# A change to a kernel

A Trainium2 kernel in raw Bass. Each change is traced through the code before it is run; then its result is given, and at the end why.

## The inputs

From the reference program:

~~~python
kernel_name = 'mk_hybrid_d1_jaxref_r4_9d0803'
~~~

The reference program's inputs, by name, type and shape:

~~~text
L0_attn_a_x: float32 [2, 2048, 256]
L0_attn_a_Wq: float32 [256, 256]
L0_attn_a_bq: float32 [256]
L0_attn_a_Wk: float32 [256, 64]
L0_attn_a_bk: float32 [64]
L0_attn_a_Wv: float32 [256, 64]
L0_attn_a_bv: float32 [64]
L0_attn_a_Wo: float32 [256, 256]
L0_attn_a_bo: float32 [256]
L0_attn_b_Wq: float32 [256, 256]
L0_attn_b_Wk: float32 [256, 256]
L0_attn_b_Wv: float32 [256, 256]
L0_attn_b_Wo: float32 [256, 256]
L0_attn_b_Wg1: float32 [256, 16]
L0_attn_b_Wg2: float32 [16, 256]
L0_attn_b_ln_w: float32 [256]
L0_attn_b_ln_b: float32 [256]
L0_ffn_cn_w1: float32 [256, 256]
L0_ffn_cn_b1: float32 [256]
L0_ffn_cn_w2: float32 [256, 128]
L0_ffn_cn_b2: float32 [128]
L0_ffn_cn_w3: float32 [128, 64]
L0_ffn_cn_b3: float32 [64]
L0_ffn_cn_w4: float32 [64, 1]
L0_ffn_cn_b4: float32 [1]
L0_ffn_gc_w1: float32 [256, 128]
L0_ffn_gc_b1: float32 [128]
L0_ffn_gc_w2: float32 [128, 64]
L0_ffn_gc_b2: float32 [64]
L0_ffn_gc_w3: float32 [64, 1]
L0_ffn_gc_b3: float32 [1]
L0_ffn_adaptive_range: float32 [1]
~~~

## The kernel

This version passes the check below. Parts that the changes do not touch are left out, as marked.

~~~python
from contextlib import ExitStack
import numpy as np
import concourse.bass as bass
from concourse import mybir
F32 = mybir.dt.float32
BF16 = mybir.dt.bfloat16
ACT = mybir.ActivationFunctionType
ALU = mybir.AluOpType
AX_X = mybir.AxisListType.X
P = 128
BATCH, SEQ, DIM = 2, 2048, 256
TOKENS = BATCH * SEQ
KT = DIM // P
CH = 512
NCH = TOKENS // CH
HEADS, KV_HEADS, HD = 16, 4, 16
GROUP = HEADS // KV_HEADS
KVD = KV_HEADS * HD
EPS = 1e-5
CPG = SEQ // CH
NKV = BATCH * KV_HEADS
STEPS = NKV * CPG
KTILES = SEQ // P
UNITS = KTILES * GROUP
QT = CH // P
KC = SEQ // CH
MAXU = GROUP * QT * KC
REDUCED = MAXU + 1
SWAPS = (MAXU // 2, MAXU // 2 + 2)
EARLY = (STEPS - KV_HEADS) * GROUP
HALF = P // 2
JP = GROUP // 2
COARSE = 4 * HD
# ... lines 34 to 40 stand in the diff
CYCLES = 3
FN = CYCLES * NCH
AHEAD = 16
NEG = 2 * GROUP * QT
S_BANK, S_RING = 3, 4
GLOBAL_AT = (3, 8)
PAIRS = ((0, 0), (0, 1), (0, 2), (1, 0), (1, 1), (0, 3), (2, 0), (1, 2), (1, 3), (2, 1), (2, 2), (2, 3))
ORDER = tuple((pair[0], 2 * pair[1] + o) if pair else None for pair in PAIRS for o in range(2))
SLOTS = len(ORDER)
LAST = (CYCLES - 1) * NCH + 1
TAIL = BATCH * CPG // 2
TILES = TOKENS // P
TPB = SEQ // P
HPK = P // HD
def hybrid_block(nc, x, wq, bq, wk, bk, wv, bv, wo, bo, lq, lk, lv, lo, g1, g2, ln_w, ln_b,
                 c1, d1, c2, d2, c3, d3, c4, d4, e1, f1, e2, f2, e3, f3, ar,
                 ident_in, cos_in, sin_in, causal_in, head_in, diag_in, sign_in, out):
    with ExitStack() as ctx:
        def sb(name, shape, dt=F32):
            return ctx.enter_context(nc.sbuf_tensor(name, shape, dt))
        def sem(name):
            return ctx.enter_context(nc.semaphore(name))
        q_scr = nc.dram_tensor("q_scr", [STEPS, GROUP, 3, HD, CH], BF16, kind="Internal").ap()
        k_scr = nc.dram_tensor("k_scr", [NKV, 3, HD, SEQ], BF16, kind="Internal").ap()
        z_scr = nc.dram_tensor("z_scr", [2, CYCLES - 1, TOKENS], F32, kind="Internal").ap()
        o_scr = nc.dram_tensor("o_scr", [STEPS, GROUP, 32, CH], F32, kind="Internal").ap()
        inv_scr = nc.dram_tensor("inv_scr", [STEPS * GROUP, CH], F32, kind="Internal").ap()
        ps = ctx.enter_context(nc.psum_tensor("ps", [P, 8, CH], F32))
        X = sb("X", [P, TILES, DIM])
        YT = sb("YT", [P, KT, TOKENS])
        ident = sb("ident", [P, P])
        wq_s = sb("wq_s", [P, KT, DIM])
        wkk_s = sb("wkk_s", [P, KT, 2 * KVD])
        wv_s = sb("wv_s", [P, KT, KVD])
        wo_s = sb("wo_s", [P, KT, DIM])
        bv_s = sb("bv_s", [P, KVD])
        c1_s = sb("c1_s", [P, KT, DIM])
        c2_s = sb("c2_s", [P, KT, P])
        c3_s = sb("c3_s", [P, 64])
        c4_s = sb("c4_s", [P, P])
        e1_s = sb("e1_s", [P, KT, P])
        e2_s = sb("e2_s", [P, 64])
        e3_s = sb("e3_s", [64, P])
        last_c = sb("last_c", [P, 2])
        lqk_s = sb("lqk_s", [P, KT, 2 * DIM])
        lvg_s = sb("lvg_s", [P, KT, 2 * DIM])
        g1_t = sb("g1_t", [HD, KT, P])
        bo_s = sb("bo_s", [P, DIM])
        lo_s = sb("lo_s", [P, KT, DIM])
        g1_s = sb("g1_s", [P, KT, HD])
        g2_s = sb("g2_s", [HD, DIM])
        cos_s = sb("cos_s", [P, TPB, HD // 2])
        sin_s = sb("sin_s", [P, TPB, HD // 2])
        causal = sb("causal", [P, P])
        head = sb("head", [P, HPK])
        ct_s = sb("ct_s", [P, KT, DIM])
        w4_s = sb("w4_s", [P, 2])
        diag = sb("diag", [P, HEADS, HD])
        bias = sb("bias", [P, 20])
        BQ, BK, BO, D1, D2, D3, D4, F1, F2, F3, AR, LW, LB, SG = 0, 2, 3, 5, 7, 8, 9, 10, 11, 12, 13, 14, 16, 18
        half_b = sb("half_b", [P, 2])
        coup = sb("coup", [P, 4])
        def col(v):
            return v.rearrange("(p a) -> p a", a=1)
        def tiled(w):
            return w.rearrange("(k p) n -> p k n", p=P)
        first_weights = [
            (wq_s[:], tiled(wq)),
            (wkk_s[:, :, 0:KVD], tiled(wk)), (wkk_s[:, :, KVD:2 * KVD], tiled(wk)), (wv_s[:], tiled(wv)),
            (bias[:, BQ:BQ + 1], col(bq[0:P])), (bias[:, BQ + 1:BQ + 2], col(bq[P:2 * P])),
            (bias[0:KVD, BK:BK + 1], col(bk)), (bias[KVD:P, BK:BK + 1], col(bk)),
# ... lines 112 to 156 left out
        vals = sb("vals", [P, NKV, KTILES, 32])
# ... lines 158 to 172 left out
        at = [0]
# ... lines 174 to 189 left out
        def qkf(c):
            return qkf_a[:, c % 2] if c < CPG else qkf_b[c % 2]
        def part(c, pt):
            return (part_a, part_b)[c // 2 % 2][:, c % 2, pt]
        at[0] = 0
        kb, qb = take(2, SEQ, dt=BF16), take(2, JP, CH, dt=BF16)
        kc, qc = take(2, SEQ, dt=BF16), take(2, JP, CH, dt=BF16)
        vst = take(2, KTILES, 32)
        at[0] = max(at[0], projections_end, WORK - 2 * SEQ)
        ka, qa = take(2, SEQ, dt=BF16), take(2, JP, CH, dt=BF16)
        def prob(u):
            return YT[:, u % 8 // CPG, u % CPG * CH:(u % CPG + 1) * CH]
        at[0] = WORK - 2 * SEQ
        a_in, a_inv = take(2, KT, CH), take(2, KT, CH)
        at[0] = 0
        th, h1, h2, h3 = take(NCH, CH), take(2, KT, CH), take(4, CH), take(2, CH)
        cs, tw = take(4, CH), take(2, KT, CH)
        first = [vals[:].rearrange("p a b d -> p (a b d)"),
                 part_b[:].rearrange("p a b c n -> p (a b c n)")[:, 0:2 * CPG * KT * CH].bitcast(F32)]
        first = [f.rearrange("p (c k n) -> p c k n", c=CPG, k=KT) for f in first]
        turned_x = [o_sb[:].rearrange("p a n -> p (a n)"), qkf_last[:, 0:2].rearrange("p a n -> p (a n)")]
        turned_x = [u.rearrange("p (t q n) -> p t q n", t=4, q=4) for u in turned_x]
        def summed(c):
            return first[c // CPG][:, c % CPG]
        at[0] = 0
# ... lines 215 to 233 left out
        names = """id_ld w0_ld w_ld consts cols c_dve c_tw n_bn n_mv n_ve n_rs n_sm n_sh n_sp n_xn n_t n_y n_bo
            p_mm p_act p_res p_mid p_low p_val v_ones kb_ones a_mm a_max
            nm_hi nm_low nm_t m_ld qk_mm exp_ok pv_mm o_ev v_st den_ld den_inv inv_st o_norm o_mm
# ... lines 237 to 240 left out
        S = {n: sem(n) for n in names}
        (id_ld, w0_ld, w_ld, consts, cols, c_dve, c_tw, n_bn, n_mv, n_ve, n_rs, n_sm, n_sh, n_sp, n_xn, n_t, n_y, n_bo,
         p_mm, p_act, p_res, p_mid, p_low, p_val, v_ones, kb_ones, a_mm, a_max,
         nm_hi, nm_low, nm_t, m_ld, qk_mm, exp_ok, pv_mm, o_ev, v_st, den_ld, den_inv, inv_st, o_norm, o_mm,
# ... lines 245 to 250 left out
        p_st, k_st = ([[sem(f"{n}{pt}{p}") for p in range(4)] for pt in range(3)] for n in ("p_st", "k_st"))
        x_ld = [sem(f"x_ld{c}") for c in range(NCH)]
# ... lines 253 to 255 left out
        def kv_of(s):
            return s // (CPG * KV_HEADS) * KV_HEADS + s % KV_HEADS
# ... lines 258 to 266 left out
        def turn_bank(st, c, kt):
            if st == 0 and c > FREE:
# ... lines 269 to 272 left out
        def qk_bank(c, n):
            return n if c < FREE else 3 + n
        def value_bank(c):
            return 3 if c < FREE else 6
        def buffer_of(c):
            return c % CPG
        def stored(eng, pt, c):
            if c >= 0:
                eng.wait_ge(p_st[pt][buffer_of(c)], STORED * (c // CPG + 1))
                eng.wait_ge(k_st[pt][buffer_of(c)], 16 * (c // CPG + 1))
# ... lines 283 to 321 left out
        def wait(eng, s, value):
            if not isinstance(value, int) or value > 0:
                eng.wait_ge(s, value)
        block = ctx.enter_context(nc.Block())
        @block.sync
        def _(sp):
# ... lines 328 to 330 left out
            for c in range(NCH):
                sp.dma_start(X[:, tiles(c), :], xr[c]).then_inc(x_ld[c], 16)
# ... lines 333 to 335 left out
            def load_queries(q_dst, p, s, done):
                for g in range(2):
                    for r in range(2):
                        row = g * HALF + r * FINE
                        for jp in range(JP):
                            sp.dma_start(q_dst[row:row + FINE, p, jp],
                                         q_scr[s, 2 * jp + g, 0:2].rearrange("r d n -> (r d) n")).then_inc(done[p], 16)
            def load_keys(k_dst, p, s, done):
                for g in range(2):
                    for r in range(2):
                        row = g * HALF + r * FINE
                        for part_row in (row, row + HD):
                            sp.dma_start(k_dst[part_row:part_row + HD, p], k_scr[kv_of(s), r]).then_inc(done[p], 16)
# ... lines 349 to 351 left out
            def load_fine(p, s, done):
                for g in range(2):
                    for r, (q_part, k_part) in enumerate(((0, 2), (2, 0))):
                        row = g * HALF + r * HD
                        sp.dma_start(qc[row:row + HD, p],
                                     q_scr[s, g:GROUP:2, q_part].rearrange("j d n -> d j n")).then_inc(done[p], 16)
                        sp.dma_start(kc[row:row + HD, p], k_scr[kv_of(s), k_part]).then_inc(done[p], 16)
# ... lines 359 to 361 left out
            def load_negated(p):
                for g in range(2):
                    for b in range(QT):
                        row, of = g * HALF + FINE, 32 * b + g * NEG // 2
                        sp.dma_start(qc[row:row + 2, p].rearrange("p j (t n) -> p (j t) n", n=P)[:, :, 32 * b:32 * b + 32],
                                     negt[of:of + NEG // 2, :]).then_inc(m_ld, 16)
            def store(c, pt, done):
                b, c4 = c // CPG, c % CPG
                sp.wait_ge(done, (3 if pt == 0 else 1) * (c + 1))
                sp.dma_start(k_scr[b * KV_HEADS:(b + 1) * KV_HEADS, pt, :, ch(c4)],
                             part(c, pt)[0:64, 2, :]).then_inc(k_st[pt][buffer_of(c)], 16)
                for kt in range(KT):
                    s = c * KV_HEADS + 2 * kt
                    sp.dma_start(q_scr[s:s + 2, :, pt].rearrange("g j d n -> (g j) d n"),
                                 part(c, pt)[:, kt, :]).then_inc(p_st[pt][buffer_of(c)], 16)
            for c in range(NCH):
# ... lines 378 to 382 left out
                store(c, 2, p_low)
                if c in (1, 2):
                    for pt in range(2):
                        stored(sp, pt, 0)
                    load_queries(qa, c - 1, c - 1, qa_ld)
                if c == CPG - 1:
                    for pt in range(2):
                        for c4 in range(CPG):
                            sp.wait_ge(k_st[pt][c4], 16)
                    load_keys(ka, 0, 0, qa_ld)
                if c == CPG:
                    load_keys(ka, 1, 1, qa_ld)
                if c == CPG + 1:
                    for pt in range(3):
                        for c4 in range(2, CPG + 2):
                            stored(sp, pt, c4)
                    for s in (0, 1):
                        load_scores(s, s)
            for pt in range(3):
                for c in (NCH - 2, NCH - 1):
                    stored(sp, pt, c)
# ... lines 404 to 488 left out
        def _(pe):
            mm = pe.matmul
            def turn_rows(st, c, kt):
                g = st * NCH + c
                if st == 0:
                    wait(pe, n_y, 2 * c + kt if c > FREE else 2 * (c - 2) + kt + 1)
# ... lines 495 to 507 left out
            def project_heads(c, n, kt):
                if kt == 0:
                    if n == 0:
                        pe.wait_ge(n_y, 2 * (c + 1))
                    if c == FREE:
# ... lines 513 to 529 left out
            for c in range(FREE):
# ... lines 531 to 536 left out
                if c + 2 <= FREE:
                    turn_chunk(0, c + 2)
            def max_mm(i, p, x):
# ... lines 540 to 542 left out
                    pe.wait_ge(qa_ld[p], LOADED_MAX * (i + 1))
                wait(pe, a_max, REDUCED * s + after_of[x])
                rows = slice(g * HALF, g * HALF + COARSE)
                mm(ps[:, bank_of[x], :], qa[rows, p, jp, qt * P:(qt + 1) * P], ka[rows, p, kc_ * CH:(kc_ + 1) * CH],
                   start=True, stop=True).then_inc(a_mm, 1)
            def out_projection(c):
                if c == 0:
                    pe.wait_ge(a_max, REDUCED * STEPS - 1)
                    pe.wait_ge(w_ld, 16 * len(weights))
                if c == NCH - 1:
                    pe.wait_ge(n_y, 2 * (NCH + 5))
                pe.wait_ge(o_norm, c + 1)
                for h in range(2):
                    wait(pe, o_res, c - 1 + h)
                    for t in (2 * h, 2 * h + 1):
                        for kt in range(KT):
                            m = mm(ps[:, last_bank(c, h), (t % 2) * DIM:(t % 2 + 1) * DIM], a_in[:, c % 2, kt, t * P:(t + 1) * P],
                                   wo_s[:, kt, :], start=kt == 0, stop=kt == KT - 1)
                m.then_inc(o_mm, 1)
            def sums(s, p, t):
                pe.wait_ge(exp_ok, UNITS * s + GROUP * (t + 1))
                if t == 0:
                    pe.wait_ge(v_st, s + 1)
                    wait(pe, o_ev, s)
                for j in range(GROUP):
                    m = mm(ps[32 * j:32 * j + 32, 7, :], vst[:, p, t, :], prob(GROUP * t + j),
                           start=t == 0, stop=t == KTILES - 1)
                m.then_inc(pv_mm, 1)
            def step(i, p, ahead, before=True):
                s = 2 * i + p
                def maxima(*those):
                    for x in those:
                        x += AHEAD
                        if x < MAXU and ahead >= 1:
                            max_mm(i + p, 1 - p, x)
                        if x >= MAXU and ahead >= 2:
                            max_mm(i + 1, p, x - MAXU)
                def scores(t, jp):
                    u = GROUP * t + 2 * jp
                    for g in range(2):
                        rows = slice(g * HALF, g * HALF + COARSE)
                        wait(pe, exp_ok, UNITS * s + u + g + 1 - S_RING)
                        mm(ps[:, S_BANK + (u + g) % S_RING, :], kb[rows, p, t * P:(t + 1) * P], qb[rows, p, jp, :],
                           start=True, stop=False)
                    if u == 0:
                        pe.wait_ge(m_ld, 16 * 2 * QT * (s + 1))
                    for g in range(2):
                        rows = slice(g * HALF, g * HALF + FINE_M)
                        mm(ps[:, S_BANK + (u + g) % S_RING, :], kc[rows, p, t * P:(t + 1) * P], qc[rows, p, jp, :],
                           start=False, stop=True).then_inc(qk_mm, 1)
                pe.wait_ge(qb_ld[p], LOADED * (i + 1))
                for t in range(KTILES):
                    maxima(4 * t, 4 * t + 1)
                    scores(t, 0)
                    scores(t, 1)
                    maxima(4 * t + 2, 4 * t + 3)
                    if ahead == 0 and t % 2 == 1 and t >= 3:
                        out_projection(t // 2 - 1)
                    if t >= 1:
                        sums(s, p, t - 1)
                    elif before:
                        sums(s - 1, 1 - p, KTILES - 1)
            def first_maxima(*those):
                for x in those:
                    max_mm(0, 0, x)
            pe.wait_ge(p_act, 3 * FREE)
            for c in range(FREE, NCH):
                x = BLOCK * (c - FREE)
                for n in range(3):
                    for kt in range(KT):
                        first_maxima(x, x + 1)
# ... lines 614 to 629 stand in the diff
            pe.wait_ge(p_act, 3 * NCH)
            pe.wait_ge(p_val, NCH)
            pe.wait_ge(kb_ones, 2)
            step(0, 0, 2, before=False)
            step(0, 1, 2)
            with pe.Fori(1, STEPS // 2 - 1) as i:
                step(i, 0, 2)
                step(i, 1, 2)
            step(STEPS // 2 - 1, 0, 1)
            step(STEPS // 2 - 1, 1, 0)
            sums(STEPS - 1, 1, KTILES - 1)
            pe.wait_ge(exp_ok, UNITS * STEPS)
            pe.wait_ge(cols, 2)
            pe.wait_ge(o_ev, STEPS)
            def feed_forward(k):
                base, pairs = k * FN, k * FN // 2
                def global_net(layer, b):
                    done = 6 * k + 3 * b + layer
                    wait(pe, f_ga, done)
                    if layer == 0:
                        pe.wait_ge(f_sum, 2 * k + b + 1)
                        for kt in range(KT):
                            m = mm(ps[:, 7, 0:1], e1_s[:, kt, :], gm[:, kt, b:b + 1], start=kt == 0, stop=kt == KT - 1)
                    if layer == 1:
                        m = mm(ps[0:64, 7, 0:1], e2_s[:], gh1[:, b:b + 1], start=True, stop=True)
                    if layer == 2:
                        m = mm(ps[:, 7, 0:1], e3_s[:], gh2[0:64, b:b + 1], start=True, stop=True)
                    m.then_inc(f_g, 1)
                def gate_turn():
                    pe.wait_ge(f_ga, 3)
                    for kt in range(KT):
                        m = pe.transpose(ps[0:HD, 7, kt * P:(kt + 1) * P], g1_s[:, kt, :], ident[:])
                    m.then_inc(w_gt, 1)
                def gate_product():
                    pe.wait_ge(w_ge, 1)
                    for kt in range(KT):
                        m = mm(ps[:, 7, kt * DIM:(kt + 1) * DIM], g1_t[:, kt, :], g2_s[:], start=True, stop=True)
                    m.then_inc(w_gm, 1)
                def first(n):
                    y, c = ORDER[n]
                    b_ = first_bank(n)
                    if y == 0:
                        pe.wait_ge(n_y, 2 * ((2 * k + 1) * NCH + c + 1))
                        w = c1_s
                    else:
                        pe.wait_ge(c_tw, 2)
                        pe.wait_ge(n_y, 2 * (2 * k + 2) * NCH)
                        w = ct_s
                    if b_ == 0:
                        wait(pe, f_as, k * NCH + begun(n))
                    wait(pe, f_d, k * NCH + middles(n - 1))
                    for mt in range(KT):
                        for kt in range(KT):
                            m = mm(ps[:, b_ + mt, :], w[:, kt, mt * P:(mt + 1) * P], YT[:, kt, ch(c)],
                                   start=kt == 0, stop=kt == KT - 1)
                    m.then_inc(f_h1, 1)
                def second(n):
                    pe.wait_ge(f_a1, base + n + 1)
                    wait(pe, f_a2, base + n)
                    for kt in range(KT):
                        m = mm(ps[:, 2, :], c2_s[:, kt, :], h1[:, n % 2, kt, :], start=kt == 0, stop=kt == KT - 1)
                    m.then_inc(f_h2, 1)
                def third(n):
                    pe.wait_ge(f_a2, base + n + 2)
                    wait(pe, f_th, k * 2 * NCH + firsts(n))
                    wait(pe, f_ze, (k * NCH + ended(n)) // 2)
                    for o in range(2):
                        m = mm(ps[64 * o:64 * o + 64, 3, :], c3_s[:], h2[:, (n + o) % 4, :], start=True, stop=True)
                    m.then_inc(f_h3, 1)
                def fourth(n):
                    pe.wait_ge(f_a3, pairs + n // 2 + 1)
# ... lines 701 to 876 left out
        def _(act):
# ... lines 878 to 884 left out
            def high(c, n):
                act.wait_ge(p_mm, 4 * c + n + 1)
                if n == 0:
                    if c not in (CPG, CPG + 1):
                        wait(act, p_low, c - 1)
                    stored(act, 0, c - CPG)
# ... lines 891 to 893 left out
            def middle(c):
                act.wait_ge(p_res, c + 1)
                stored(act, 1, c - CPG)
# ... lines 897 to 899 left out
            for c in range(FREE):
# ... lines 901 to 905 left out
                if c + 2 <= FREE:
                    put_rows(0, c + 2)
            for c in range(FREE, NCH):
# ... lines 909 to 913 left out
            def collect(s, i, p):
                act.wait_ge(pv_mm, KTILES * (s + 1))
                wait(act, o_st[p], 16 * i)
                act.copy(o_sb[:, p, :], ps[:, 7, :]).then_inc(o_ev, 1)
            def step(i, p, before=True):
                s = 2 * i + p
                for t in range(KTILES):
                    for j in range(GROUP):
                        u = GROUP * t + j
                        act.wait_ge(qk_mm, UNITS * s + u + 1)
                        if j == 0:
                            wait(act, pv_mm, KTILES * s + t - 1)
                        fn(prob(u), ps[:, S_BANK + u % S_RING, :], ACT.Exp, scale=HD ** -0.5).then_inc(exp_ok, 1)
                    if t == 0 and before:
                        collect(s - 1, i - 1 + p, 1 - p)
            step(0, 0, before=False)
# ... lines 930 to 943 left out
            def feed_forward(k):
# ... lines 945 to 992 left out
                def coupled(n):
                    y, c = ORDER[n]
                    b, i = c // CPG, updates(n)
# ... lines 996 to 1092 left out
            def values_gate(n, p):
                act.wait_ge(l_vg, n + 1)
                wait(act, l_s, n - 1)
                values = ps[:, 1, 0:DIM].rearrange("p (k i a d) -> p k i a d", k=KT, a=2, d=HD)
                for kt in range(KT):
                    m = fn(v_heads(p, kt), values[:, kt], ACT.Copy, scale=0.5)
# ... lines 1099 to 1145 left out
        def _(dve):
# ... lines 1147 to 1153 left out
            dve.memset(vals[:, :, :, HD:32], 1.0).then_inc(v_ones, 1)
            def moments_of(st, c):
                g = st * NCH + c
                wait(dve, n_mv, g - 1)
                for t in range(4):
                    m = dve.bn_stats(bn6[:, c % 2, t], X[:, 4 * c + t, :])
                m.then_inc(n_bn, 1)
                dve.wait_ge(n_bn, g + 1)
                wait(dve, n_rs, g - NCH + 1)
                if st >= 2:
                    dve.wait_ge(n_sh, g - 2 * NCH + 1)
                for t in range(4):
                    m = dve.bn_aggr(moments[:, c, t], bn6[:, c % 2, t])
                m.then_inc(n_mv, 1)
            def scaled(st, c):
                g = st * NCH + c
                dve.wait_ge(n_rs, g + 1)
                wait(dve, n_t, 2 * (g - 1))
                for t in range(4):
                    m = dve.tensor_scalar(xn[:, c % 2, t], X[:, 4 * c + t, :], moments[:, c, t, 0:1], root4[:, c, t:t + 1],
                                          ALU.subtract, ALU.mult)
                m.then_inc(n_xn, 1)
# ... lines 1176 to 1178 left out
            def batch_sum(k, b):
                dve.wait_ge(f_csum, k * NCH + CPG * (b + 1))
                dve.tensor_reduce(gm[:, :, b:b + 1], gmc[:, :, CPG * b:CPG * (b + 1)], AX_X, ALU.add).then_inc(f_sum, 1)
            def batch_coupling(k, b):
                dve.wait_ge(f_ga, 6 * k + 3 * b + 3)
                dve.tensor_scalar(cb[:, b:b + 1], gth[:, b:b + 1], coup[:, 3:4], coup[:, 2:3], ALU.mult, ALU.add).then_inc(f_cb, 1)
                dve.wait_ge(f_cb, 2 * k + b + 1)
            def put_values(c):
                b = c // CPG
                dve.wait_ge(p_mm, 4 * (c + 1))
                dve.tensor_tensor(vals[:, b * KV_HEADS:(b + 1) * KV_HEADS, 4 * (c % CPG):4 * (c % CPG) + 4, 0:HD]
                                  .rearrange("p g t d -> p t g d"),
                                  ps[:, value_bank(c), 0:4 * KVD].rearrange("p (t g d) -> p t g d", t=4, g=KV_HEADS),
                                  bv_s[:].rearrange("p (a g d) -> p a g d", a=1, g=KV_HEADS).broadcast_to((P, 4, KV_HEADS, HD)),
                                  ALU.add).then_inc(p_val, 1)
            def residue(c):
                dve.wait_ge(p_act, 3 * (c + 1))
                dve.tensor_tensor(qkf(c), qkf(c), part(c, 0), ALU.subtract).then_inc(p_res, 1)
            def low(c):
                dve.wait_ge(p_mid, c + 1)
                stored(dve, 2, c - CPG)
                dve.tensor_tensor(part(c, 2), qkf(c), part(c, 1), ALU.subtract).then_inc(p_low, 1)
            dve.wait_ge(v_ones, 1)
            for c in range(2):
                dve.wait_ge(x_ld[c], 16)
                moments_of(0, c)
            for c in range(2):
                scaled(0, c)
            dve.wait_ge(x_ld[2], 16)
            moments_of(0, 2)
            dve.wait_ge(w0_ld, 16 * len(first_weights))
            for c in range(FREE):
                scaled(0, c + 2)
                if c + 3 < NCH:
                    dve.wait_ge(x_ld[c + 3], 16)
                    moments_of(0, c + 3)
                residue(c)
                put_values(c)
                low(c)
            def constants():
                dve.wait_ge(w_ld, 16 * len(weights))
                dve.tensor_scalar(ct_s[:, 0, :], c1_s[:, 1, :], bias[:, SG:SG + 1], -1.0, ALU.mult, ALU.mult).then_inc(c_tw, 1)
                dve.tensor_scalar(ct_s[:, 1, :], c1_s[:, 0, :], bias[:, SG:SG + 1], None, ALU.mult).then_inc(c_tw, 1)
                dve.tensor_copy(w4_s[0:64, 0:1], last_c[0:64, 0:1])
                dve.tensor_copy(w4_s[64:P, 1:2], last_c[64:P, 0:1])
                dve.tensor_copy(c4_s[:], last_c[:, 0:1].broadcast_to((P, P))).then_inc(cols, 1)
                dve.tensor_copy(e3_s[:], last_c[0:64, 1:2].broadcast_to((64, P))).then_inc(cols, 2)
                dve.tensor_scalar(half_b[:, 0:1], bias[:, D4:D4 + 1], 0.5, None, ALU.mult)
                dve.tensor_scalar(half_b[:, 1:2], bias[:, F3:F3 + 1], 0.5, None, ALU.mult).then_inc(c_dve, 1)
                dve.memset(coup[:, 2:3], 0.1)
                dve.tensor_scalar(coup[:, 1:2], bias[:, AR:AR + 1], 0.3, None, ALU.mult)
                dve.tensor_scalar(coup[:, 3:4], bias[:, AR:AR + 1], 0.7, None, ALU.mult).then_inc(c_dve, 1)
            def row_maxima(s, p):
                dve.wait_ge(a_max, REDUCED * (s + 1) - 1)
                dve.tensor_reduce(mxq[:], mx[:, p].rearrange("p (a b) -> p a b", b=KC), AX_X, ALU.max).then_inc(a_max, 1)
            def negated_high(s, last=False):
                dve.wait_ge(a_max, REDUCED * (s + 1) + (0 if last else 1))
                wait(dve, nm_t, s)
                dve.tensor_scalar(negq[:].rearrange("p (g r a) -> p g r a", g=2, r=2)[:, :, 0, :],
                                  mxq[:].rearrange("p (g a) -> p g a", g=2), -1.0, None, ALU.mult).then_inc(nm_hi, 1)
            def negated_low(s):
                dve.wait_ge(nm_hi, s + 1)
                parts = negq[:].rearrange("p (g r a) -> p g r a", g=2, r=2)
                dve.scalar_tensor_tensor(out=parts[:, :, 1, :], in0=mxq[:].rearrange("p (g a) -> p g a", g=2), scalar=-1.0,
                                         in1=parts[:, :, 0, :], op0=ALU.mult, op1=ALU.subtract).then_inc(nm_low, 1)
            def negated_turn(s):
                dve.wait_ge(nm_low, s + 1)
                wait(dve, m_ld, 16 * 2 * QT * s)
                dve.transpose(negt[:], negq[:]).then_inc(nm_t, 1)
            def maxima(s, p, before=True):
                for x in range(MAXU):
# ... lines 1250 to 1257 stand in the diff
                        if x == 1:
                            negated_high(s - 1)
                        if x == 2:
                            negated_low(s - 1)
# ... lines 1262 to 1267 stand in the diff
            with dve.Fori(2, STEPS // 2) as i:
                maxima(2 * i, 0)
                maxima(2 * i + 1, 1)
            row_maxima(STEPS - 1, 1)
            negated_high(STEPS - 1, last=True)
            negated_low(STEPS - 1)
            negated_turn(STEPS - 1)
            constants()
            dve.wait_ge(den_ld, 16)
            dve.reciprocal(den[0:EARLY], den[0:EARLY]).then_inc(den_inv, 1)
            def normalised(c):
                dve.wait_ge(o_ld[c % 2], 16 * 2 * KT * (c // 2 + 1))
                dve.tensor_tensor(a_in[:, c % 2], a_in[:, c % 2], a_inv[:, c % 2], ALU.mult).then_inc(o_norm, 1)
            def add_attention(c):
                dve.wait_ge(o_mm, c + 1)
                for h in range(2):
                    own = slice(4 * c + 2 * h, 4 * c + 2 * h + 2)
                    m = dve.tensor_tensor(X[:, own, :], ps[:, last_bank(c, h), :].rearrange("p (t n) -> p t n", t=2), X[:, own, :],
                                          ALU.add)
                m.then_inc(o_res, 1)
                dve.wait_ge(o_res, c + 1)
            def last_inverses():
                dve.wait_ge(den_ld, 32)
                dve.reciprocal(den_last[:], den_last[:]).then_inc(den_inv, 1)
            dve.wait_ge(n_bo, NCH)
            for c in range(NCH - 1):
                normalised(c)
                if c >= 1:
                    add_attention(c - 1)
                    moments_of(1, c - 1)
                if 2 <= c < 4:
                    scaled(1, c - 2)
            add_attention(NCH - 2)
            moments_of(1, NCH - 2)
            scaled(1, 2)
            chunk_sum(0, 0)
            last_inverses()
            scaled(1, 3)
            chunk_sum(0, 1)
            scaled(1, 4)
            normalised(NCH - 1)
            chunk_sum(0, 2)
            scaled(1, 5)
            chunk_sum(0, 3)
            batch_sum(0, 0)
            add_attention(NCH - 1)
            moments_of(1, 7)
            scaled(1, 6)
            chunk_sum(0, 4)
            scaled(1, 7)
            def feed_forward(k):
                base = k * FN
                def update(n):
                    y, c = ORDER[n]
                    p, done = updates(n) % 2, k * 2 * NCH + updates(n + 1)
                    by = cs[:, updates(n) % 4, :].rearrange("p (a n) -> p a n", a=1).broadcast_to((P, KT, CH))
                    own, at_ = YT[:, :, ch(c)], first_bank(n)
                    dve.wait_ge(f_cs, done)
                    if y == 1:
                        dve.wait_ge(f_h1, k * 2 * NCH + firsts(n + 1))
                        dve.tensor_tensor(own, by, summed(c), ALU.mult)
                        dve.tensor_tensor(tw[:, p], ps[:, at_:at_ + KT, :], by, ALU.mult).then_inc(f_tw, 1)
                    else:
                        dve.tensor_tensor(tw[:, p], own, by, ALU.mult).then_inc(f_tw, 1)
                    dve.wait_ge(f_tw, done)
                    dve.tensor_tensor(summed(c), summed(c), tw[:, p], ALU.add).then_inc(f_up, 1)
                    if y == 1:
                        dve.tensor_tensor(own, ps[:, at_:at_ + KT, :], own, ALU.subtract).then_inc(f_d, 1)
                def last_coupling(q):
                    b, own, done = q // 2, slice(2 * q, 2 * q + 2), k * NCH // 2 + q + 1
# ... lines 1338 to 1364 left out
                for n in range(LAST):
                    if is_update(n):
                        update(n)
                    if n == CPG + 2:
# ... lines 1369 to 1379 left out
                if k == 0:
                    moments_of(2, 0)
# ... lines 1382 to 1385 left out
                if k == 0:
                    moments_of(2, 1)
                joined(2)
                last_coupling(2)
                if k == 0:
                    moments_of(2, 2)
                joined(3)
                if k == 0:
                    moments_of(2, 3)
# ... lines 1395 to 1460 left out
            def pipeline(n, p, place):
                if is_tile(n):
                    mask(n, 0)
                    mask(n, 1)
                if is_tile(n - 1):
                    gated(n - 1, 1 - p)
                if is_tile(n):
                    mask(n, 2)
                if is_tile(n - 1):
                    dve.wait_ge(l_bn, n)
                if is_tile(n):
                    mask(n, 3)
                if is_tile(n - 1):
                    variance(n - 1, 1 - p)
                if is_tile(n + 2):
                    rope_products(n + 2, p, place)
                if is_tile(n - 1):
                    normalise(n - 1, 1 - p)
                if is_tile(n + 2):
                    rope_sums(n + 2, p)
                if is_tile(n) and is_tile(n + 1):
                    state(n, isinstance(n, int) and n % TPB == TPB - 1)
                if is_tile(n - 2):
                    residual(n - 2)
                if isinstance(n, int) and n + 1 < TAIL:
                    moments_of(2, TAIL + n + 1)
                if isinstance(n, int) and n >= TILES - 2:
                    for c in ((0,), (1,), (2, 3), (4, 5))[n - TILES + 2]:
                        dve.wait_ge(l_x, 4 * (c + 1))
                        moments_of(3, c)
            def clear_tiles():
                dve.tensor_reduce(parity[:, 0:1], head[:].rearrange("p (j a) -> p a j", a=2)[:, 0:1, :], AX_X, ALU.add).then_inc(l_par, 1)
                dve.tensor_reduce(parity[:, 1:2], head[:].rearrange("p (j a) -> p a j", a=2)[:, 1:2, :], AX_X, ALU.add).then_inc(l_par, 1)
                dve.memset(v_x, 0.0).then_inc(l_vz, 1)
            feed_forward(0)
            dve.memset(s_x, 0.0).then_inc(l_sx, 1)
            moments_of(2, TAIL)
            through_tiles(dve, pipeline)
            dve.wait_ge(l_x, TILES)
            moments_of(3, NCH - 2)
            chunk_sum(1, 0)
            moments_of(3, NCH - 1)
            for v in range(1, 5):
                chunk_sum(1, v)
                if v == CPG - 1:
                    batch_sum(1, 0)
            feed_forward(1)
        @block.gpsimd
        def _(pool):
            def root(st, c):
                g = st * NCH + c
                pool.wait_ge(n_mv, g + 1)
                wait(pool, n_xn, g - NCH + 1)
                pool.tensor_tensor(var4[:, c], moments[:, c].rearrange("p t a -> p a t")[:, 1, :], eps4[:], ALU.add).then_inc(n_ve, 1)
                if st >= 1:
                    pool.tensor_tensor(shift4[:, c], moments[:, c].rearrange("p t a -> p a t")[:, 0, :], minus4[:],
                                       ALU.mult).then_inc(n_sm, 1)
                pool.wait_ge(n_ve, g + 1)
                pool.tensor_tensor(root4[:, c], var4[:, c], mhalf4[:], ALU.pow).then_inc(n_rs, 1)
                if st >= 1:
                    pool.wait_ge(n_rs, g + 1)
                    pool.wait_ge(n_sm, g - NCH + 1)
                    pool.tensor_tensor(shift4[:, c], shift4[:, c], root4[:, c], ALU.mult).then_inc(n_sh, 1)
            def add_bias(c):
                pool.wait_ge(n_xn, c + 1)
                pool.tensor_tensor(X[:, tiles(c), :], X[:, tiles(c), :],
                                   bo_s[:].rearrange("p (a n) -> p a n", a=1).broadcast_to((P, 4, DIM)), ALU.add).then_inc(n_bo, 1)
            def residue(c):
                pool.wait_ge(p_act, 3 * (c + 1))
                pool.tensor_tensor(qkf(c), qkf(c), part(c, 0), ALU.subtract).then_inc(p_res, 1)
            def low(c):
                pool.wait_ge(p_mid, c + 1)
# ... lines 1533 to 1558 stand in the diff
                values(2 * i + 1, 1)
            pool.wait_ge(w_ld, 16 * len(weights))
            for c in range(NCH):
                add_bias(c)
            pool.wait_ge(n_bo, NCH)
            for c in range(NCH):
                root(1, c)
            def token_parts(k, q):
                b, own, done = q // 2, slice(2 * q, 2 * q + 2), 4 * (k * NCH // 2 + q)
                whole = (P, 2, 2, 4)
                pool.wait_ge(zt_ld[q], 16 * 2 * (k + 1))
                pool.wait_ge(f_cb, 2 * k + b + 1)
                pool.wait_ge(n_sh, 2 * k * NCH + 2 * q + 2)
                wait(pool, f_mx, k * NCH // 2)
                pool.tensor_tensor(c_tok[:], z_tok[:, :, own, :], coup[:, 1:2].rearrange("p (a b c) -> p a b c", a=1, b=1)
                                   .broadcast_to(whole), ALU.mult).then_inc(f_co, 1)
                pool.wait_ge(f_co, done + 1)
                pool.tensor_tensor(c_tok[:], c_tok[:], cb[:, b:b + 1].rearrange("p (a b c) -> p a b c", a=1, b=1)
                                   .broadcast_to(whole), ALU.add).then_inc(f_co, 1)
                pool.wait_ge(f_co, done + 2)
                pool.tensor_tensor(prod4[:], c_tok[:, 0], c_tok[:, 1], ALU.mult)
                pool.tensor_tensor(ab4[:, 1], c_tok[:, 0], c_tok[:, 1], ALU.add).then_inc(f_co, 1)
                pool.wait_ge(f_co, done + 3)
                pool.tensor_tensor(ab4[:, 0], one4[:, 0:1, :].broadcast_to((P, 2, 4)), prod4[:], ALU.subtract).then_inc(f_co, 1)
                pool.wait_ge(f_co, done + 4)
                alpha, beta = (ab4[:, i].rearrange("p c (a t) -> p c a t", a=1).broadcast_to(whole) for i in range(2))
                pool.tensor_tensor(own4[:, own], norm4[:, own], alpha, ALU.mult).then_inc(f_pa, 1)
                pool.tensor_tensor(turn4[:, own], norm4[:, own], beta, ALU.mult)
                pool.wait_ge(f_pa, done // 4 + 1)
                pool.tensor_tensor(own1[:, own], own4[:, own], one4[:].rearrange("p (a b) t -> p a b t", a=1).broadcast_to(whole),
                                   ALU.add).then_inc(f_pre, 1)
            for q in range(2):
                token_parts(0, q)
            def columns(n, p):
                if isinstance(n, int):
                    pool.wait_ge(n_y, 2 * min(2 * NCH + n // 4 + 1, 3 * NCH))
                wait(pool, l_vg, n - 1)
                pool.tensor_copy(y_st8[:, p], YT[:, :, bass.ds(n * P, P)]).then_inc(l_ys, 1)
            def output_root(n, p):
                pool.wait_ge(l_ve, n + 1)
                wait(pool, l_n, n - 1)
                pool.tensor_tensor(rstd[:, p:p + 1], var_e[:, p:p + 1], mhalf4[:, 0:1], ALU.pow).then_inc(l_rs, 1)
            def spread(c):
                g = 2 * NCH + c
                by = [norm4[:, c, i].rearrange("p (t n) -> p t n", n=1).broadcast_to((P, 4, DIM)) for i in range(2)]
                pool.wait_ge(n_sh, g - NCH + 1)
                pool.wait_ge(n_t, 2 * (g - 1))
                pool.tensor_tensor(xn[:, c % 2], X[:, tiles(c), :], by[0], ALU.mult).then_inc(n_sp, 1)
                pool.wait_ge(n_sp, c + 1)
                pool.tensor_tensor(xn[:, c % 2], xn[:, c % 2], by[1], ALU.add).then_inc(n_xn, 1)
            token_parts(0, 2)
            root(2, 0)
            spread(0)
            token_parts(0, 3)
            root(2, 1)
            columns(0, 0)
            spread(1)
            columns(1, 1)
            root(2, 2)
            spread(2)
            root(2, 3)
            spread(3)
            columns(2, 0)
            root(2, TAIL)
            for n in range(6):
                columns(n + 3, 1 - n % 2)
                output_root(n, n % 2)
                if n + 1 < TAIL:
                    root(2, TAIL + n + 1)
            pool.wait_ge(n_y, 2 * 3 * NCH)
            with pool.Fori(3, TILES // 2 - 2) as i:
# ... lines 1630 to 1633 left out
            for n in range(TILES - 4, TILES):
# ... lines 1635 to 1637 left out
                for c in {TILES - 3: (0,), TILES - 2: (1,)}.get(n, ()):
                    root(3, c)
            for c in range(2, NCH):
                root(3, c)
# ... lines 1642 to 1681 left out
~~~

## The check

Each version is built for the chip and then run in the instruction-level simulator with its race detector on. The run must end, and the outputs must be finite and agree with the reference within bounds. A version can fail by a data race, a semaphore race, a deadlock, NaN or inf, wrong values, a read of memory that it has not written, or a refusal by the build. The simulator fills memory that was never written with NaN and refuses most reads of bytes that still belong to an earlier tile. The race detector takes semaphore waits and drains, with what follows from them, as order. Queue order serves between TensorE's matmuls and transposes, except in the row-tile case below; on another engine it does not order a compute instruction's write after an earlier compute instruction's read, whatever the distance. It also counts as data races, when nothing orders them, two engines on one PSUM bank and 32-partition quadrant, reads included; two matmuls from different row tiles of one tiling mode into one bank and quadrant; and two Pool instructions in which different Q7 cores both read or both write the same 16 partitions, the cores being counted from each operand's start partition. A wait on an engine's compute instruction covers its earlier compute instructions. Most reads of SBUF or PSUM bytes last written under another tensor's name are refused, padding included.

## Change 1, to the kernel above

~~~diff
--- before.py
+++ after.py
@@ -34,7 +34,7 @@
 FINE = 2 * HD
 FINE_M = FINE + 2
 STORED = 16 * KT
-FREE = NCH - 2
+FREE = CPG
 BLOCK = MAXU // (NCH - FREE)
 LOADED_MAX = 16 * 16
 LOADED = 16 * (16 + 8)
@@ -614,16 +614,13 @@
                         project_heads(c, n, kt)
                         x += 2
                     if n < KT and c + 1 < NCH:
-                        first_maxima(x, x + 1)
                         if n == 0:
                             pe.wait_ge(n_xn, c + 2)
                         turn_rows(0, c + 1, n)
-                        x += 2
                 for t in (0, 2):
                     first_maxima(x, x + 1)
                     project_values(c, t, t + 1)
                     x += 2
-                first_maxima(*range(x, BLOCK * (c - FREE + 1)))
             for x in range(AHEAD):
                 max_mm(0, 1, x)
             pe.wait_ge(n_y, 2 * NCH)
@@ -1250,8 +1247,14 @@
                     at_ = (x % 2 * JP * QT + x // 2 // KC) * KC + x // 2 % KC
                     dve.wait_ge(a_mm, MAXU * s + x + 1)
                     dve.tensor_reduce(mx[:, p, at_:at_ + 1], ps[:, bank_of[x], :], AX_X, ALU.max).then_inc(a_max, 1)
-                    if not before and x % BLOCK == 20:
-                        put_values(FREE + x // BLOCK)
+                    if not before and x >= BLOCK and x % BLOCK == 2:
+                        put_values(FREE + x // BLOCK - 1)
+                    if not before and x == 4:
+                        scaled(0, NCH - 2)
+                        dve.wait_ge(x_ld[NCH - 1], 16)
+                        moments_of(0, NCH - 1)
+                    if not before and x == BLOCK + 4:
+                        scaled(0, NCH - 1)
                     if before:
                         if x == 0:
                             row_maxima(s - 1, 1 - p)
@@ -1262,6 +1265,7 @@
                         if x == 3:
                             negated_turn(s - 1)
             maxima(0, 0, before=False)
+            put_values(NCH - 1)
             maxima(1, 1)
             maxima(2, 0)
             maxima(3, 1)
@@ -1533,26 +1537,28 @@
                 stored(pool, 2, c - CPG)
                 pool.tensor_tensor(part(c, 2), qkf(c), part(c, 1), ALU.subtract).then_inc(p_low, 1)
             pool.wait_ge(consts, 4)
-            for c in range(NCH):
+            for c in range(NCH - 1):
                 root(0, c)
-            pool.wait_ge(n_rs, NCH)
-            for pt in range(3):
-                for c in range(2, CPG + 2):
-                    stored(pool, pt, c)
-            pool.wait_ge(p_low, CPG + 2)
-            pool.memset(kc[FINE:FINE_M], 1.0).then_inc(kb_ones, 1)
-            pool.memset(kc[HALF + FINE:HALF + FINE_M], 1.0).then_inc(kb_ones, 1)
-            pool.wait_ge(kb_ones, 2)
+            pool.wait_ge(n_rs, NCH - 1)
             def values(s, p):
                 wait(pool, pv_mm, KTILES * (s - 1))
                 pool.tensor_copy(vst[:, p].rearrange("p t d -> p (t d)"),
                                  vals[:, kv_of(s)].rearrange("p t d -> p (t d)")).then_inc(v_st, 1)
+            for c in range(FREE, NCH):
+                residue(c)
+                low(c)
+                if c == FREE:
+                    root(0, NCH - 1)
+            for pt in range(3):
+                for c in range(2, CPG + 2):
+                    stored(pool, pt, c)
+            pool.wait_ge(p_low, NCH)
+            pool.memset(kc[FINE:FINE_M], 1.0).then_inc(kb_ones, 1)
+            pool.memset(kc[HALF + FINE:HALF + FINE_M], 1.0).then_inc(kb_ones, 1)
+            pool.wait_ge(kb_ones, 2)
             pool.wait_ge(p_val, CPG)
             values(0, 0)
             values(1, 1)
-            for c in range(FREE, NCH):
-                residue(c)
-                low(c)
             pool.wait_ge(p_val, NCH)
             with pool.Fori(1, STEPS // 2) as i:
                 values(2 * i, 0)
~~~

### Trace

1. The hunks in order.
   - `FREE` goes from 6 to `CPG` = 4. `BLOCK = MAXU // (NCH - FREE)` becomes 64 // 4 = 16. The change also reaches `qk_bank`, `value_bank`, `turn_bank` and every loop split at `FREE`.
   - TensorE loses the maxima beside the row turns and the final filler.
   - VectorE's first `maxima` pass gets `put_values` at new x, plus `scaled(0, 6)`, `moments_of(0, 7)` and `scaled(0, 7)`. `put_values(7)` follows that pass.
   - Pool runs `root(0, 7)` late and does `residue`/`low` for chunks 4 to 7. The `kc` memsets and first `values` follow those. Semaphores touched include n_rs, p_res, p_low, kb_ones and v_st.

2. Maxima count on TensorE. Each c emits two maxima per (n, kt), which is 3·2·2 = 12, and two per t, which is 4: 16 in all, equal to `BLOCK`. c = 4 covers x 0–15, c = 5 covers 16–31, c = 6 covers 32–47 and c = 7 covers 48–63. VectorE's 64 a_mm waits are all met, with no gap or repeat.

3. Chunk coverage on VectorE.
   - The FREE loop, c = 0..3, runs `scaled(0, 2..5)`, `moments_of(0, 3..6)`, and residue, values and low for 0..3.
   - In `maxima(0, 0)`, x = 4 gives `scaled(0, 6)` and moments 7, and x = 20 gives `scaled(0, 7)`.
   - `put_values` is called at x = 18 (4 + 1 − 1 = 4), x = 34 (5) and x = 50 (6); 7 comes after the loop.
   - Each chunk appears exactly once.

4. Can x = 4 block? `scaled(0, 6)` needs n_rs 7, which Pool's roots 0..6 give from moments 0..6. It also needs n_t ≥ 10: `if c + 2 <= FREE` turns chunks up to 4, so n_t reaches 10. The slot `xn[:, 0]` was chunk 4's and is turned by then. `moments_of(0, 7)` has its own x_ld[7] wait, and n_mv 6 covers the `bn6` slot. It closes.

5. Can x = 20 block? It needs n_t 12; chunk 5 is turned during c = 4, before x = 16.
   - It also needs n_rs 8 from `root(0, 7)`, which stands behind Pool's residue(4) and low(4).
   - residue(4) needs p_act 15, which follows TensorE's c = 4 products. low(4) needs p_mid 5, which ACT's middle(4) gives after p_res 5.
   - `root(0, 7)` needs n_mv 8, issued at x = 4.
   - No link needs a maximum beyond 20. TensorE asks n_xn 7 in c = 5 (x = 4 suffices) and n_xn 8 in c = 6, after about x = 34 (x = 20 suffices). No cycle appears.

6. Can the values waits block? At x = 18, a_mm is 19, so TensorE is already in c = 5 and p_mm 20 arrives without VectorE. Likewise x = 34 needs p_mm 24 and x = 50 needs 28. The final call needs 32. TensorE's value bank 6 is next reused late in the following block, at x = 28, 44 and 60, after the put at 18, 34 or 50. The exact bank wait is left out, but this timing gives it nothing to deadlock on.

7. Now p_low and p_res, incremented by VectorE for 0..3 and Pool for 4..7. The moved Pool line `wait_ge(p_low, CPG + 2)` used to order the two engines before residue(6). Can Pool's low(4) count towards SP's p_low ≥ 4 while VectorE's low(3) is pending? ACT's `high(4)` is in the exempted pair and has no p_low wait, and p_mid 5 does not imply low(3).
   - TensorE's c = 4 issues `first_maxima(0, 1)` before `project_heads(4, 0, 0)`, and `max_mm` contains `wait_ge(qa_ld[p], 256)`.
   - That count needs `load_keys(ka, 0, 0, qa_ld)`: 8 query DMAs plus 8 key DMAs, 16·16 = 256. SP issues the keys after `store(3, 2, p_low)`, that is after p_low ≥ 4.
   - Pool's low(4) needs chunk 4's products, hence that wait has already passed on VectorE's increments alone. residue(3) precedes low(3), so p_res is ordered too.
   - The guard on the qa_ld wait is in a left-out line; it must fire by the first maximum, or those operands would be unloaded. The question closes.

8. WAR on `part_a` and `qkf_b`.
   - high(4) and middle(4) overwrite chunk 0's slots. `stored(act, 0, 0)` and `stored(act, 1, 0)` cover the DMAs.
   - VectorE's low(0) read is ordered by ACT's p_low ≥ 1 at chunk 2, and low(1) by p_low ≥ 2 at chunk 3.
   - high(6) waits p_low 5 (low(4)), and high(7) waits 6.
   - Pool's `low` waits `stored(pool, 2, c - CPG)`. Its qkf read follows residue through p_res, ACT and p_mid.

9. PSUM at the switch. Bank 3 was `value_bank(3)` and becomes `qk_bank(4, 0)`. put_values(3) precedes low(3) on VectorE, and step 7's chain puts low(3) before TensorE's c = 4 products. The Trainium skill's PSUM page asks for ordering by bank and quadrant, which this supplies. Chunk 3's heads are freed by p_act ≥ 12. Old turn banks are freed by n_y 10, asked at `project_heads(4, 0, 0)`. For c > 4, `turn_rows` waits n_y 2c + kt, so each single-bank turn follows the previous put.

10. The Pool memsets. `kc[32:34]` and `kc[96:98]` start at other partitions, so different Q7 cores serve them; the Trainium skill's GPSIMD page says consecutive Pool instructions are no barrier between cores. `wait_ge(p_low, NCH)` now waits on low(7) and covers the earlier residues, lows and `root(0, 7)`, even though n_rs is only waited to 7. `kb_ones` 2 then precedes `values`. SP's load_fine touches other rows of `kc`.

11. The `stored` waits after low(7). p_st[pt][2] ≥ 32 could also see chunk 6's increments. Each producer of chunk 6 first waited for chunk 2's stores, so no mix can meet it. `load_scores` still waits the stores of chunks 2..5, which follow the reads of the first-half buffers. `vst` is now written later than before, and TensorE waits v_st in `sums`. `values(0, 0)` reads batch 0 under p_val 4, which the FREE loop completes.

12. The ACT body for c ≥ FREE is left out. It now interleaves turns for c = 4, 5 and 6 instead of 6 alone; the printed n_y formula holds for all three. The riskiest new access is Pool's low(4) sharing p_low with VectorE, closed by the qa_ld wait ahead of chunk 4's projection. No fault remains in the printed lines, so the forecast is a pass, with modest doubt for the hidden bank waits.

Verdict before the run: it passes the check (chance of passing: 78 in 100).

### Result

The version passed the check. It also gave the right result on a Trainium2 chip.

## Why change 1 passed

A near version failed with a data race:

~~~text
RaceCondition: Serialization hazard (Pool instruction with Q7 core 2 writing SBUF partitions 32-47 then Pool instruction with Q7 core 0 writing SBUF partitions 32-47): the earlier instruction is Pool instruction #29 and engine Pool is only synchronized with Pool instructions through #28 when the current instruction issues; two Q7 cores both reading, or both writing, the same 16 SBUF partitions at the same time can corrupt data and hang the Pool engine (seen on trn2 hardware). Make the Pool engine wait for the earlier instruction's completion before it issues the current one.
Earlier instruction:
[cut]
~~~

From that version to this one:

~~~diff
--- before.py
+++ after.py
@@ -1553,5 +1553,5 @@
                 for c in range(2, CPG + 2):
                     stored(pool, pt, c)
-            pool.wait_ge(p_low, CPG + 2)
+            pool.wait_ge(p_low, NCH)
             pool.memset(kc[FINE:FINE_M], 1.0).then_inc(kb_ones, 1)
             pool.memset(kc[HALF + FINE:HALF + FINE_M], 1.0).then_inc(kb_ones, 1)
~~~

The weakest place is the Pool queue, where the `kc` memsets now follow `residue` and `low` for chunks 4 to 7. `low(7)` is a 128-partition operation, so its Q7 core 2 writes partitions 32-47. `pool.memset(kc[FINE:FINE_M], 1.0)` starts at partition 32, so its core 0 serves 32-47.

The message states the deciding rule: two Q7 cores writing the same 16 partitions need a completion wait between them, and queue order is not enough. The Trainium skill's GPSIMD page agrees that consecutive Pool instructions are no barrier between cores.

`pool.wait_ge(p_low, NCH)` supplies the wait, since the eighth p_low increment is `low(7)`'s. The near version waited for `CPG + 2` = 6, which only reaches `low(5)`. `low(7)`'s own p_mid wait implies `residue(7)` and all before it finished, which fits "only synchronized with Pool instructions through #28". Instruction #29 is then likely `low(7)`; the message cuts the name.

In the kernel before the change, 6 sufficed because the memsets stood before Pool's first `residue`, with `pool.wait_ge(n_rs, NCH)` covering the roots and `kb_ones` 2 coming before `residue(6)`. The final version also gave the right result on a chip; no chip run of the near version is shown.

The trace in hindsight. The forecast was right. No step's conclusion is false, but step 10's phrase that "different Q7 cores serve them" does not hold between the two memsets: counted from each operand's start, core 0 serves both, and the difference is from cores 2 and 6 of `low(7)`. Step 10 decided it: it read `wait_ge(p_low, NCH)` as a wait on `low(7)` that covers the earlier Pool work before the memsets. It did not name the pair, core 2 of `low(7)` against core 0 of the memset on partitions 32-47. Step 12 ranked the shared p_low count as riskier; step 7's 256-count chain through `load_keys` orders that.

Step 6 left value-bank reuse to an unseen wait, step 7 a `qa_ld` guard, and step 12 the ACT body for chunks from `FREE`. The passing run reported no race or deadlock from any of them.

To carry over. When Pool work is moved ahead of a Pool write with a different start partition, recount the semaphore value that must cover the last moved instruction, counting Q7 cores from each operand's start.
